# A change to a kernel

A Trainium2 kernel in raw Bass. Each change is traced through the code before it is run; then its result is given, and at the end why.

## The inputs

From the reference program:

~~~python
kernel_name = 'mk_seq_postln_d1_jaxref_r8_d7400a'
_drawn_inputs = setup_inputs
def setup_inputs(seed: int=0):
    np.random.seed(seed)
    _w = jnp.asarray
    def _L0_attn_setup():
        import jax, jax.numpy as jnp
        import numpy as np
        B, N, D, H = (8, 128, 128, 16)
        HD = D // H
        SCALE = HD ** (-0.5)
        key = jax.random.key(seed)
        k1, k2, k3, k4, k5 = jax.random.split(key, 5)
        return {'x': jax.random.normal(k1, (B, N, D), dtype=jnp.float32), 'qkv_w': jax.random.normal(k2, (3 * D, D), dtype=jnp.float32) * 0.02, 'qkv_b': jax.random.normal(k3, (3 * D,), dtype=jnp.float32) * 0.02, 'fc_w': jax.random.normal(k4, (D, D), dtype=jnp.float32) * 0.02, 'fc_b': jax.random.normal(k5, (D,), dtype=jnp.float32) * 0.02}
    _L0_attn_in = _L0_attn_setup()
    def _L0_ffn_setup():
        import jax, jax.numpy as jnp
        import numpy as np
        D_IN, D_HID = (128, 512)
        def _ternary(key, shape):
            return jax.random.randint(key, shape, -1, 2).astype(jnp.float32)
        def _tlin(x, w, s):
            return jnp.einsum('bsi,oi->bso', x, w) * s
        key = jax.random.key(seed)
        ks = jax.random.split(key, 12)
        inv = lambda fan: 1.0 / np.sqrt(fan).astype(np.float32)
        return {'x': jax.random.normal(ks[0], (4, 256, D_IN), dtype=jnp.float32), 'w1_w': _ternary(ks[1], (D_HID, D_IN)), 'w1_s': jax.random.uniform(ks[2], (D_HID,), dtype=jnp.float32) * inv(D_IN), 'w2_w': _ternary(ks[3], (D_HID, D_IN)), 'w2_s': jax.random.uniform(ks[4], (D_HID,), dtype=jnp.float32) * inv(D_IN), 'h1_w': _ternary(ks[5], (D_HID, D_HID)), 'h1_s': jax.random.uniform(ks[6], (D_HID,), dtype=jnp.float32) * inv(D_HID), 'h2_w': _ternary(ks[7], (D_HID, D_HID)), 'h2_s': jax.random.uniform(ks[8], (D_HID,), dtype=jnp.float32) * inv(D_HID), 'w3_w': _ternary(ks[9], (D_IN, D_HID)), 'w3_s': jax.random.uniform(ks[10], (D_IN,), dtype=jnp.float32) * inv(D_HID)}
    _L0_ffn_in = _L0_ffn_setup()
    _d = {'L0_attn_x': _L0_attn_in['x'], 'L0_attn_qkv_w': _L0_attn_in['qkv_w'], 'L0_attn_qkv_b': _L0_attn_in['qkv_b'], 'L0_attn_fc_w': _L0_attn_in['fc_w'], 'L0_attn_fc_b': _L0_attn_in['fc_b'], 'L0_ffn_w1_w': _L0_ffn_in['w1_w'], 'L0_ffn_w1_s': _L0_ffn_in['w1_s'], 'L0_ffn_w2_w': _L0_ffn_in['w2_w'], 'L0_ffn_w2_s': _L0_ffn_in['w2_s'], 'L0_ffn_h1_w': _L0_ffn_in['h1_w'], 'L0_ffn_h1_s': _L0_ffn_in['h1_s'], 'L0_ffn_h2_w': _L0_ffn_in['h2_w'], 'L0_ffn_h2_s': _L0_ffn_in['h2_s'], 'L0_ffn_w3_w': _L0_ffn_in['w3_w'], 'L0_ffn_w3_s': _L0_ffn_in['w3_s']}
    _x0 = _d['L0_attn_x']
    _d['L0_attn_x'] = jax.random.normal(jax.random.fold_in(jax.random.key(seed), 1), (4, 512, 128), dtype=_x0.dtype)
    del _x0
    return _d
def setup_inputs(seed=0):
    import zlib
    import numpy as np
    out = dict(_drawn_inputs(seed))
    spreads = {}
    factors = {'L0_attn_qkv_w': 8.0,
     'L0_attn_qkv_b': 8.0,
     'L0_attn_fc_w': 8.0,
     'L0_attn_fc_b': 5.495,
     'L0_ffn_w1_w': 8.0,
     'L0_ffn_w1_s': 8.0,
     'L0_ffn_w2_w': 8.0,
     'L0_ffn_w2_s': 8.0,
     'L0_ffn_h1_w': 8.0,
     'L0_ffn_h1_s': 8.0,
     'L0_ffn_h2_w': 8.0,
     'L0_ffn_h2_s': 8.0,
     'L0_ffn_w3_w': 8.0,
     'L0_ffn_w3_s': 8.0}
    for name, (base, spread) in spreads.items():
        noise = np.random.default_rng([zlib.crc32(name.encode()), seed]).standard_normal(out[name].shape)
        drawn = base * np.exp(spread * noise) if base else spread * noise
        out[name] = jnp.asarray(drawn.astype(out[name].dtype))
    for name, factor in factors.items():
        out[name] = (out[name] * factor).astype(out[name].dtype)
    return out
~~~

## The kernel

This version passes the check below. Parts that the changes do not touch are left out, as marked.

~~~python
import numpy as np
import concourse.bass as bass
from concourse import mybir
from contextlib import ExitStack
def post_ln_block_kernel(
    nc: bass.Bass,
    x: bass.AP,
    qkv_w: bass.AP,
    qkv_b: bass.AP,
    fc_w: bass.AP,
    fc_b: bass.AP,
    w1_w: bass.AP,
    w1_s: bass.AP,
    w2_w: bass.AP,
    w2_s: bass.AP,
    h1_w: bass.AP,
    h1_s: bass.AP,
    h2_w: bass.AP,
    h2_s: bass.AP,
    w3_w: bass.AP,
    w3_s: bass.AP,
    out: bass.AP,
):
    F32, F32R, BF16 = mybir.dt.float32, mybir.dt.float32r, mybir.dt.bfloat16
    ALU = mybir.AluOpType
    ACT = mybir.ActivationFunctionType
    AX = mybir.AxisListType
    P = 128
    B, N, D = x.shape
    H = 16
    HD = D // H
    HID = w1_w.shape[0]
    SCALE = float(HD) ** -0.5
    EPS = 1e-5
    NT = N // P
    NK = HID // P
    GH = 4
    NG = H // GH
    GT = GH * NT
    BT = NG * GT
    NPART = 3
    SLOTS = 6
    SR = SLOTS * HD
    MROW = 96
    VW = 32
    FIRST_LEAD, FIRST_MT = 28, 20
    LEAD = 28
    TWO_ONES = float(np.array([0x3F803F80], np.uint32).view(np.float32)[0])
    WT = 3 + 2 * NK
    NS = 2
    NP = 8
    assert D == P and HID == 512 and N == 512 and H == 16
    with ExitStack() as ctx:
        def sb(name, shape, dt):
            return ctx.enter_context(nc.sbuf_tensor(name, shape, dt))
        def sem(name):
            return ctx.enter_context(nc.semaphore(name))
        def bank(name):
            return ctx.enter_context(nc.psum_tensor(name, [P, 512], F32))
        s_bank = [bank(f"s_bank{i}") for i in range(NS)]
        st_bank = [bank(f"st_bank{i}") for i in range(3)]
        pv_bank = bank("pv_bank")
        f_bank = [bank(f"f_bank{i}") for i in range(2)]
        t_bank = f_bank[1]
        t_bank16 = t_bank[:, :].bitcast(BF16)
        ident = sb("ident", [P, P], F32)
        ident16 = sb("ident16", [P, P], BF16)
        h1_nat = sb("h1_nat", [P, NK, HID], F32)
        work = sb("work", [P, 6, N], F32)
        y = sb("y", [P, NT, D], F32)
# ... lines 71 to 80 left out
        qkb = sb("qkb", [P, 2], F32)
# ... lines 82 to 86 left out
        x_in = sb("x_in", [P, NT, D], F32)
        x_res = sb("x_res", [P, NT, D], F32)
        xT = sb("xT", [P, N], F32)
        qk_f = [sb(f"qk_f{i}", [P, N], F32) for i in range(2)]
        qk_r = [sb(f"qk_r{i}", [P, N], F32) for i in range(2)]
        parts = [sb(f"parts{i}", [P, SLOTS, N], BF16) for i in range(2)]
        stack = [sb(f"stack{i}", [P, H, N], BF16) for i in range(2)]
        v_sb = sb("v_sb", [P, NT, H, VW], F32)
        negmax = sb("negmax", [P, 2, GH, NT], F32)
        mres = sb("mres", [P, GH, NT], F32)
        mparts = sb("mparts", [P, NPART, GH, NT], BF16)
        mT = sb("mT", [NPART * GH * NT, P], BF16)
        prob = sb("prob", [P, NP, N], F32)
        oT = sb("oT", [P, N], F32)
        rden = sb("rden", [P, NT * GH], F32)
# ... lines 102 to 117 left out
        ld_qkv, ld_qkb, ld_vb, ld_fcb, ld_x, ld_res, ld_w, ld_h, ld_w3, ld_s = (
            sem(n) for n in ("ld_qkv", "ld_qkb", "ld_vb", "ld_fcb", "ld_x", "ld_res", "ld_w", "ld_h", "ld_w3", "ld_s"))
        st_out = sem("st_out")
        ids, ones, zeros, vzero = sem("ids"), sem("ones"), sem("zeros"), sem("vzero")
        ps_wq, ev_wq = sem("ps_wq"), sem("ev_wq")
        ps_wt, hi_wt, ev_wt = sem("ps_wt"), sem("hi_wt"), sem("ev_wt")
        ps_xT, ev_xT = sem("ps_xT"), sem("ev_xT")
        ps_qk, ev_qk = sem("ps_qk"), sem("ev_qk")
        qk_step, qk_parts = ([sem(f"{n}{i}") for i in range(2)] for n in ("qk_step", "qk_parts"))
        ps_v, ev_v = sem("ps_v"), sem("ev_v")
        rep = [sem(f"rep{h}") for h in range(H)]
        ps_s, ev_s = sem("ps_s"), sem("ev_s")
        m_step, m_parts, ps_mT, ev_mT = (sem(n) for n in ("m_step", "m_parts", "ps_mT", "ev_mT"))
        mrow = [sem(f"mrow{j}") for j in range(NG)]
        ps_st, ev_st, ps_pv = sem("ps_st"), sem("ev_st"), sem("ps_pv")
# ... lines 133 to 143 left out
        def wait(eng, s, value):
            if not isinstance(value, int) or value > 0:
                eng.wait_ge(s, value)
        PLACE = {
# ... lines 148 to 174 left out
            "xT_in": [5],
            "qk": [6, 8],
            "qk_in": [8, 9],
            "split": [10, 12, 11, 12, 13, 14, 14, 15],
            "spread": [16, 32, 48, 3],
            "wt": [17, 21, 25, 29, 33, 37, 41, 46, 49, 52, 57],
            "wt_hi": [18, 22, 26, 30, 34, 38, 43, 47, 50, 55, 58],
# ... lines 182 to 185 left out
        LN_STEPS = 5
        def order(s):
            now, nxt, prev = s < B, s + 1 < B, s >= 1
            at = {}
            def put(name, n, cost, *item):
                at.setdefault(PLACE[name][n], []).append((cost, item))
# ... lines 192 to 239 left out
            if nxt:
# ... lines 241 to 243 left out
                    put("qk", i, 0.9, "qk", i)
                for i in range(2):
                    put("qk_in", i, 0, "qk_in", i)
                for k in range(4):
                    for i in range(2):
                        put("split", 2 * k + i, 0, "split", k, i)
                for j in range(NG - 1):
                    put("spread", j, 0, "spread", j)
            if s == 0:
# ... lines 253 to 285 left out
            return placed
        def prologue():
            return ([("xT",), ("xT_in",), ("qk", 0), ("qk", 1), ("qk_in", 0), ("qk_in", 1)]
                    + [("split", k, i) for i in range(2) for k in range(4)] + [("spread", j) for j in range(2)]
                    + [("v",)] + [("s", m) for m in range(GT)] + [("m_split", 0)] + [("s", m) for m in range(GT, FIRST_MT)]
                    + [("mT", 0), ("mT_in", 0)] + [("s", m) for m in range(FIRST_MT, FIRST_LEAD)] + [("v_in",)]
                    + [("spread", j) for j in range(2, NG)])
        def program(slots):
            for s in slots:
                for it in (order(s) if s >= 0 else prologue()):
                    yield s, it
        ALL = range(-1, B + 1)
        last_banks = [s_bank[0:2] + st_bank[:2], f_bank + [pv_bank, st_bank[2]]]
        def w1_bank(s, k):
            return last_banks[0][k] if s == B else f_bank[0]
        def w2_bank(s, k):
            return last_banks[1][k] if s == B else f_bank[1]
        def h_bank(s, layer, k):
            return last_banks[layer][k] if s == B else f_bank[k % 2]
        block = ctx.enter_context(nc.Block())
        @block.sync
        def _(sp):
            sp.dma_start(x_in[:, :, :], x[0].rearrange("(t p) c -> p t c", p=P)).then_inc(ld_x, 16)
            sp.dma_start(qkv_nat, qkv_w.rearrange("(t p) c -> p t c", p=P)).then_inc(ld_qkv, 16)
            sp.dma_start(fc_nat, fc_w).then_inc(ld_qkv, 16)
            qkv_bh = qkv_b.rearrange("(h k d) -> k h d", k=3, d=HD)
            for i in range(2):
                sp.dma_start(qkb[:, i:i + 1], qkv_bh[i]).then_inc(ld_qkb, 16)
            def more_loads():
                for i, w in enumerate((w1_w, w2_w)):
                    sp.dma_start(w_nat[:, i, :, :], w.rearrange("(t p) c -> p t c", p=P)).then_inc(ld_w, 16)
                for i, w in enumerate((h1_w, h2_w)):
                    sp.dma_start(h_nat[i], w.rearrange("(t p) c -> p t c", p=P)).then_inc(ld_h, 16)
                sp.dma_start(w3_nat, w3_w).then_inc(ld_w3, 16)
                sp.dma_start(x_res[:, :, :], x[0].rearrange("(t p) c -> p t c", p=P)).then_inc(ld_res, 16)
                for t in range(NT):
                    sp.dma_start(fcb[:, t, :], fc_b.partition_broadcast(P)).then_inc(ld_fcb, 16)
                sp.dma_start(s3[:, :], w3_s.unsqueeze(1)).then_inc(ld_s, 16)
                for i, w in enumerate((w1_s, w2_s, h1_s, h2_s)):
                    sp.dma_start(hs[:, i, :], w.rearrange("(k p) -> p k", p=P),
                                 allow_slow_non_contiguous=True).then_inc(ld_s, 16)
            for t in range(NT):
                sp.dma_start(vb[:, t, :].rearrange("p (h d) -> p h d", d=HD),
                             qkv_bh[2].partition_broadcast(P)).then_inc(ld_vb, 16)
            def spread(b, j):
                if b == 0:
                    wait(sp, ones, 2 * (j + 1))
                    wait(sp, zeros, 2 * (j + 1))
                wait(sp, ps_st, BT * (b - 1) + GT * (j + 1))
                for i in range(2):
                    wait(sp, qk_parts[i], b + 1)
                    for h in range(GH * j, GH * (j + 1)):
                        sp.dma_start(stack[i][0:SR, h, :],
                                     parts[i][HD * h:HD * h + HD, :, :]).then_inc(rep[h], 16)
            for s, it in program(ALL):
                if it[0] == "xT_in" and s + 2 < B:
                    wait(sp, ps_xT, s + 2)
                    sp.dma_start(x_in[:, :, :], x[s + 2].rearrange("(t p) c -> p t c", p=P)).then_inc(ld_x, 16)
                elif it[0] == "spread":
                    j = it[1]
                    spread(s if s >= 0 and j == NG - 1 else s + 1, j)
                elif it[0] == "mT_in":
                    g = NG * s + it[1] if s >= 0 else 0
                    wait(sp, ev_mT, g + 1)
                    j = it[1] % NG
                    sp.dma_start(stack[0][MROW:MROW + NPART, GH * j:GH * (j + 1), :], mT[:, :]).then_inc(mrow[j], 16)
                    if s == -1:
                        more_loads()
                elif it[0] == "ln" and it[1] == 2 and it[2] % 2 == 0 and s < B:
                    wait(sp, ln_step, 8 * (s - 1) + 1)
                    sp.dma_start(x_res[:, :, :], x[s].rearrange("(t p) c -> p t c", p=P)).then_inc(ld_res, 16)
                elif it[0] == "ln" and it[1] == 4 and it[2] % 2 == 1:
                    b = it[2] // 2
                    wait(sp, y_ok, b + 1)
                    sp.dma_start(out[b].rearrange("(t p) c -> p t c", p=P), y[:, :, :]).then_inc(st_out, 16)
            sp.wait_ge(st_out, 16 * B)
        @block.tensor
        def _(pe):
            def transpose4(dst, src):
                for t in range(4):
                    last = nc.tensor.transpose(dst[:, t * P:(t + 1) * P], src(t), ident[:, :])
                return last
            pe.wait_ge(ids, 4)
            pe.wait_ge(ld_qkv, 32)
            for t in range(3):
                nc.tensor.transpose(f_bank[0][:, t * P:(t + 1) * P], qkv_nat[:, t, :], ident[:, :])
            nc.tensor.transpose(f_bank[0][:, 3 * P:4 * P], fc_nat, ident[:, :]).then_inc(ps_wq, 1)
            def scores_q(m, b):
                j, c, qt = m // GT, (m % GT) // NT, m % NT
                h = GH * j + c
                if qt == 0:
                    wait(pe, rep[h], 16 * 2 * (b + 1))
                wait(pe, ev_s, b * BT + m + 1 - NS)
                nc.tensor.matmul(s_bank[(b * BT + m) % NS][:, :], stack[0][0:MROW, h, qt * P:(qt + 1) * P],
                                 stack[1][0:MROW, h, :], start=True, stop=True).then_inc(ps_s, 1)
            def scores_k(n, b):
                j, kt, c = n // GT, (n % GT) // GH, n % GH
                h = GH * j + c
                if n % GT == 0:
                    wait(pe, mrow[j], 16 * (b + 1))
                wait(pe, ev_st, b * BT + n - 2)
                nc.tensor.matmul(st_bank[(b * BT + n) % 3][:, :], stack[1][:, h, kt * P:(kt + 1) * P], stack[0][:, h, :], start=True, stop=True).then_inc(ps_st, 1)
            def pv(g, kt):
                wait(pe, ev_st, (NT * g + kt + 1) * GH)
                if kt == 0:
                    wait(pe, ev_pv, g)
                    wait(pe, ev_v, g // NG + 1)
                j = g % NG
                for c in range(GH):
                    last = nc.tensor.matmul(pv_bank[VW * c:VW * c + VW, :], v_sb[:, kt, GH * j + c, :],
                                            prob[:, (GH * kt + c) % NP, :], start=kt == 0, stop=kt == NT - 1)
                last.then_inc(ps_pv, 1)
            def split_mm(dst, lefts, rights, first, last):
                pairs = [(w, v) for w in lefts for v in rights]
                for n, (w, v) in enumerate(pairs):
                    mm = nc.tensor.matmul(dst, w, v, start=first and n == 0, stop=last and n == len(pairs) - 1)
                return mm
            def step(s, it, wparts):
# ... lines 404 to 427 left out
                elif what == "v":
# ... lines 429 to 434 left out
                    else:
                        wait(pe, ev_qk, 1)
                    for t in range(NT):
                        last = nc.tensor.matmul(f_bank[0][:, t * P:(t + 1) * P], xT[:, t * P:(t + 1) * P],
                                                qkvT[:, 2, :], start=True, stop=True)
                    last.then_inc(ps_v, 1)
                elif what == "mT":
                    g = NG * s + it[1] if s >= 0 else 0
                    wait(pe, m_parts, g + 1)
                    if g < 2:
                        wait(pe, ev_qk, 2 * (g + 1))
                    elif s >= 1 and it[1] == 3:
                        wait(pe, ev_h, NK * (2 * s - 1))
                    else:
                        wait(pe, ev_oT, g - 1)
                    nc.tensor.transpose(t_bank16[0:NPART * GT, 0:P],
                                        mparts[:, :, :, :].rearrange("p m c t -> p (m c t)"), ident16[:, :]).then_inc(ps_mT, 1)
                elif what == "oT":
                    g = NG * s + it[1]
                    wait(pe, ev_pv, g + 1)
                    j = it[1]
                    if j == -1 and s + 1 < B:
                        wait(pe, ev_qk, 2 * (s + 2))
                    elif j == -1:
                        wait(pe, ln_step, 8 * (s - 2) + 5)
# ... lines 460 to 603 left out
        def wt_dst(u, part):
            if u < 2:
                return w12T[part][:, u, :]
            if u < 2 + 2 * NK:
                return hT[part][:, u - 2, :]
            return w3T[part][:, :, :].rearrange("p k c -> p (k c)")
        @block.scalar
        def _(act):
            act.wait_ge(ids, 4)
            nc.scalar.activation(warm[:, :], ident[:, 0:1], ACT.Exp)
            act.wait_ge(ld_qkb, 32)
            for s, it in program(ALL):
                what = it[0]
                if what == "st":
                    r = GT * it[1] + it[2]
                    n = BT * s + r
                    if n % GH == 0:
                        wait(act, ps_pv, n // GH - 1)
                    act.wait_ge(ps_st, n + 1)
                    nc.scalar.activation(prob[:, r % NP, :], st_bank[n % 3][:, :], ACT.Exp, scale=SCALE).then_inc(ev_st, 1)
                elif what == "xT_in":
                    act.wait_ge(ps_xT, s + 2)
                    if s >= 0:
                        act.wait_ge(ps_v, s + 1)
                    nc.scalar.activation(xT[:, :], t_bank[:, :], ACT.Copy).then_inc(ev_xT, 1)
                elif what == "qk_in":
                    b, i = s + 1, it[1]
                    act.wait_ge(ps_qk, 2 * b + i + 1)
                    wait(act, qk_parts[i], b)
                    nc.scalar.activation(qk_f[i][:, :], f_bank[i][:, :], ACT.Identity, bias=qkb[:, i:i + 1]).then_inc(ev_qk, 1)
                elif what == "mT_in":
                    g = NG * s + it[1] if s >= 0 else 0
                    act.wait_ge(ps_mT, g + 1)
                    if g:
                        act.wait_ge(mrow[(g - 1) % NG], 16 * ((g - 1) // NG + 1))
                    nc.scalar.activation(mT[:, :], t_bank16[0:NPART * GT, 0:P], ACT.Copy).then_inc(ev_mT, 1)
                elif what == "oT_in":
                    g = NG * s + it[1]
                    act.wait_ge(ps_pv, NT * (g + 1))
                    wait(act, ps_oT, g)
                    nc.scalar.activation(oT[:, :], pv_bank[:, :], ACT.Copy).then_inc(ev_pv, 1)
                elif what == "aT_in":
                    act.wait_ge(ps_aT, s)
                    wait(act, ps_fc, s - 1)
                    nc.scalar.activation(aT[:, :], t_bank[:, :], ACT.Copy).then_inc(ev_aT, 1)
                elif what == "w12":
                    k = it[1]
                    n = NK * (s - 1) + k
                    if n == 0:
                        act.wait_ge(ld_s, 16 * 5)
                    act.wait_ge(ps_w1, n + 1)
                    wait(act, ev_w2, n - 1)
                    nc.scalar.activation(silu[:, k % 2, :], w1_bank(s, k)[:, :], ACT.Silu, scale=hs[:, 0, k:k + 1]).then_inc(ev_w1, 1)
                elif what == "h":
                    layer, k = it[1], it[2]
                    n = NK * (2 * (s - 1) + layer) + k
                    act.wait_ge(ps_h, n + 1)
                    wait(act, lo_g, n - 1)
                    nc.scalar.activation(gf[:, k % 2, :], h_bank(s, layer, k)[:, :], ACT.Gelu, scale=hs[:, 2 + layer, k:k + 1]).then_inc(ev_h, 1)
                elif what == "w3_in":
                    act.wait_ge(ps_w3, s)
                    wait(act, ps_w3T, s - 1)
                    src = last_banks[0][0] if s == B else f_bank[0]
                    nc.scalar.activation(mlpT[:, :], src[:, :], ACT.Copy, scale=s3[:, :]).then_inc(ev_w3, 1)
                elif what == "wt_hi":
                    u = it[1]
                    act.wait_ge(ps_wt, u + 1)
                    nc.scalar.activation(wt_dst(u, 0), f_bank[0][:, :], ACT.Copy).then_inc(hi_wt, 1)
        @block.vector
        def _(dve):
            def k_rows(j):
                rows = stack[1][:, GH * j:GH * (j + 1), :].rearrange("p h n -> p (h n)").bitcast(F32)
                nc.vector.memset(rows[32:64, :], 0.0).then_inc(ones, 1)
                nc.vector.memset(rows[64:P, :], TWO_ONES).then_inc(ones, 1)
            k_rows(0)
            k_rows(1)
            dve.wait_ge(ps_wq, 1)
            for i in range(3):
                nc.vector.tensor_copy(qkvT[:, i, :].rearrange("p (h d) -> p h d", d=HD),
                                      f_bank[0][:, 0:3 * D].rearrange("p (h k d) -> p k h d", k=3, d=HD)[:, i]).then_inc(ev_wq, 1)
            nc.vector.tensor_copy(fcT[:, :], f_bank[0][:, 3 * D:4 * D]).then_inc(ev_wq, 1)
            k_rows(2)
            k_rows(3)
            sums = t_bank[:, :].rearrange("p (a w) -> p a w", w=VW)
            def layernorm(k, count):
                b, second = count // 2, count % 2
                if k == 0 and not second:
                    dve.wait_ge(ps_fc, b + 1)
                    dve.wait_ge(resb, b + 1)
                    nc.vector.tensor_tensor(res[:, :, :].rearrange("p t c -> p (t c)"), f_bank[0][:, :],
                                            x_res[:, :, :].rearrange("p t c -> p (t c)"), ALU.add).then_inc(ln_step, 1)
                elif k == 0:
                    dve.wait_ge(ps_w3T, b + 1)
                    nc.vector.tensor_tensor(res[:, :, :].rearrange("p t c -> p (t c)"), t_bank[:, :],
                                            x1[:, :, :].rearrange("p t c -> p (t c)"), ALU.add).then_inc(ln_step, 1)
                elif k == 1:
                    dve.wait_ge(ln_step, 4 * count + 1)
                    for t in range(NT):
                        last = nc.vector.bn_stats(stats[:, t, :], res[:, t, :])
                    last.then_inc(ln_step, 1)
                elif k == 2:
                    dve.wait_ge(ln_step, 4 * count + 2)
                    for t in range(NT):
                        last = nc.vector.bn_aggr(mv[:, t, :], stats[:, t, :])
                    last.then_inc(ln_step, 1)
                elif k == 3:
                    dve.wait_ge(ln_step, 4 * count + 3)
                    nc.vector.tensor_scalar(rstd[:, 0, :], mv[:, :, 1], EPS, None, ALU.add).then_inc(ln_step, 1)
                else:
                    dve.wait_ge(rs_ok, count + 1)
                    if second:
                        wait(dve, st_out, 16 * b)
                    dst, done = ((x1, x1_ok), (y, y_ok))[second]
                    for t in range(NT):
                        last = nc.vector.tensor_scalar(dst[:, t, :], res[:, t, :], mv[:, t, 0:1], rstd[:, 1, t:t + 1],
                                                       ALU.subtract, ALU.mult)
                    last.then_inc(done, 1)
            def low_part(u):
                dve.wait_ge(ev_wt, u + 1)
                mx = nc.vector.tensor_reduce(wlow[:, u:u + 1], wt_dst(u, 1).bitcast(F32), AX.X, ALU.max,
                                             apply_absolute_value=True)
                if u == WT - 1:
                    mx.then_inc(lo_max, 1)
            for s, it in program(ALL):
                what = it[0]
                if what == "s":
                    mm = it[1]
                    m = BT * max(s, 0) + mm
                    c, qt = (m % GT) // NT, m % NT
                    g = m // GT
                    if m % GT == 0:
                        wait(dve, m_parts, g - 1)
                    dve.wait_ge(ps_s, m + 1)
                    nc.vector.tensor_reduce(negmax[:, g % 2, c, qt:qt + 1], s_bank[m % NS][:, :], AX.X,
                                            ALU.max, negate=True).then_inc(ev_s, 1)
                elif what == "split":
                    b, k, i = s + 1, it[1], it[2]
                    n = 2 * b + i
                    pt = parts[i]
                    A, Bs, C = ((0, 1, 2), (3, 4), 5) if i == 0 else ((0, 3, 5), (1, 4), 2)
                    if k == 0:
                        dve.wait_ge(ev_qk, n + 1)
                        if b:
                            for h in range(H):
                                dve.wait_ge(rep[h], 16 * 2 * b)
                        nc.vector.tensor_copy(pt[:, A[0], :], qk_f[i][:, :]).then_inc(qk_step[i], 1)
                    elif k == 1:
                        dve.wait_ge(qk_step[i], 3 * b + 1)
                        nc.vector.tensor_tensor(qk_r[i][:, :], qk_f[i][:, :], pt[:, A[0], :], ALU.subtract).then_inc(qk_step[i], 1)
                        for a in A[1:]:
                            nc.vector.tensor_copy(pt[:, a, :], pt[:, A[0], :])
                    elif k == 2:
                        dve.wait_ge(qk_step[i], 3 * b + 2)
                        nc.vector.tensor_copy(pt[:, Bs[0], :], qk_r[i][:, :]).then_inc(qk_step[i], 1)
                    else:
                        dve.wait_ge(qk_step[i], 3 * b + 3)
                        nc.vector.tensor_copy(pt[:, Bs[1], :], pt[:, Bs[0], :])
                        nc.vector.tensor_tensor(pt[:, C, :], qk_r[i][:, :], pt[:, Bs[0], :], ALU.subtract).then_inc(qk_parts[i], 1)
                elif what == "v_in":
                    b = max(s, 0)
                    dve.wait_ge(ps_v, b + 1)
                    if b == 0:
                        dve.wait_ge(ld_vb, 16 * NT)
                        dve.wait_ge(vzero, 2)
                    wait(dve, ps_pv, NG * NT * b)
                    nc.vector.tensor_tensor(v_sb[:, :, :, 0:HD].rearrange("p t h d -> p (t h) d"),
                                            f_bank[0][:, :].rearrange("p (a d) -> p a d", d=HD),
                                            vb[:, :, :].rearrange("p t (h d) -> p (t h) d", d=HD), ALU.add).then_inc(ev_v, 1)
                elif what == "oT_rec":
                    g = NG * s + it[1]
# ... lines 774 to 830 left out
                elif what == "wt_lo":
                    u = it[1]
                    dve.wait_ge(hi_wt, u + 1)
                    nc.vector.tensor_tensor(wt_dst(u, 1), f_bank[0][:, :], wt_dst(u, 0).bitcast(F32), ALU.subtract).then_inc(ev_wt, 1)
                    if u:
                        low_part(u - 1)
                elif what == "w_low":
# ... lines 838 to 840 left out
                    dve.wait_ge(ps_low, 1)
                    nc.vector.tensor_reduce(wflag[:, :], f_bank[0][0:1, 0:P], AX.X, ALU.max).then_inc(low_ok, 1)
        @block.gpsimd
        def _(pool):
            nc.gpsimd.memset(ident[:, :], 0.0).then_inc(ids, 1)
            nc.gpsimd.memset(ident16[:, :], 0.0).then_inc(ids, 1)
            pool.wait_ge(ids, 2)
            for m in (ident, ident16):
                nc.gpsimd.affine_select(out=m[:, :], in_=m[:, :], compare_op=ALU.not_equal, fill=1.0, base=0,
                                        pattern=[[-1, P]], channel_multiplier=1).then_inc(ids, 1)
            pool.wait_ge(ids, 4)
            for j in range(NG):
                rows = stack[0][:, GH * j:GH * (j + 1), :].rearrange("p h n -> p (h n)").bitcast(F32)
                wait(pool, zeros, 2 * j)
                nc.gpsimd.memset(rows[32:64, :], 0.0).then_inc(zeros, 1)
                pool.wait_ge(zeros, 2 * j + 1)
                nc.gpsimd.memset(rows[64:P, :], 0.0).then_inc(zeros, 1)
            pool.wait_ge(zeros, 2 * NG)
            nc.gpsimd.memset(v_sb[:, :, :, :], 0.0).then_inc(vzero, 1)
            pool.wait_ge(vzero, 1)
            nc.gpsimd.memset(v_sb[:, :, :, HD:HD + 1], 1.0).then_inc(vzero, 1)
            nc.gpsimd.memset(mhalf[:, :], -0.5).then_inc(vzero, 1)
            def inv_sqrt(count):
                pool.wait_ge(ln_step, 4 * count + 4)
                if count == 0:
                    pool.wait_ge(vzero, 3)
                nc.gpsimd.tensor_tensor(rstd[:, 1, :], rstd[:, 0, :], mhalf[:, :], ALU.pow).then_inc(rs_ok, 1)
            for s, it in program(ALL):
                what = it[0]
                if what == "ln" and it[1] == 3:
                    inv_sqrt(it[2])
                elif what == "m_split":
                    g = NG * s + it[1] if s >= 0 else 0
                    pool.wait_ge(ev_s, GT * (g + 1))
                    wait(pool, ps_mT, g)
                    nm = negmax[:, g % 2]
                    nc.gpsimd.tensor_copy(mparts[:, 0, :, :], nm).then_inc(m_step, 1)
                    pool.wait_ge(m_step, 3 * g + 1)
                    nc.gpsimd.tensor_tensor(mres[:, :, :], nm, mparts[:, 0, :, :], ALU.subtract).then_inc(m_step, 1)
                    pool.wait_ge(m_step, 3 * g + 2)
                    nc.gpsimd.tensor_copy(mparts[:, 1, :, :], mres[:, :, :]).then_inc(m_step, 1)
                    pool.wait_ge(m_step, 3 * g + 3)
                    nc.gpsimd.tensor_tensor(mparts[:, 2, :, :], mres[:, :, :], mparts[:, 1, :, :],
                                            ALU.subtract).then_inc(m_parts, 1)
                elif what == "pv" and it[1] == 1 and it[2] == 0 and s < B:
                    if s == 0:
                        pool.wait_ge(ld_fcb, 16 * NT)
                    pool.wait_ge(ld_res, 16 * (s + 1))
                    nc.gpsimd.tensor_tensor(x_res[:, :, :], x_res[:, :, :], x_res[:, :, :], ALU.add).then_inc(res2, 1)
                    pool.wait_ge(res2, s + 1)
                    nc.gpsimd.tensor_tensor(x_res[:, :, :], x_res[:, :, :], fcb[:, :, :], ALU.add).then_inc(resb, 1)
                elif what == "w12_hi" and s < B:
                    k = it[1]
                    n = NK * (s - 1) + k
                    pool.wait_ge(hi0, n + 1)
                    nc.gpsimd.tensor_tensor(act0[1][:, k, :], hf[:, k % 2, :], act0[0][:, k, :].bitcast(F32),
                                            ALU.subtract).then_inc(lo0, 1)
                elif what == "h" and s < B:
                    layer, k = it[1], it[2]
# ... lines 900 to 904 left out
_INS = ['L0_attn_x', 'L0_attn_qkv_w', 'L0_attn_qkv_b', 'L0_attn_fc_w', 'L0_attn_fc_b', 'L0_ffn_w1_w', 'L0_ffn_w1_s',
        'L0_ffn_w2_w', 'L0_ffn_w2_s', 'L0_ffn_h1_w', 'L0_ffn_h1_s', 'L0_ffn_h2_w', 'L0_ffn_h2_s', 'L0_ffn_w3_w',
        'L0_ffn_w3_s']
_OUTS = [((4, 512, 128), 'float32')]
def kernel(**inputs):
# ... lines 910 to 915 left out
    for name in _INS:
        a = _np.ascontiguousarray(inputs[name])
        arrays[f"in_{name}_dram"] = a
        args.append(nc.dram_tensor(f"in_{name}_dram", a.shape, _mybir.dt.from_np(a.dtype), kind="ExternalInput").ap())
    for i, (shape, dtype) in enumerate(_OUTS):
        dt = _mybir.dt.from_np(_np.dtype(dtype))
        args.append(nc.dram_tensor(f"out_{i}_dram", shape, dt, kind="ExternalOutput").ap())
# ... lines 923 to 927 left out
~~~

## The check

Each version is built for the chip and then run in the instruction-level simulator with its race detector on. The run must end, and the outputs must be finite and agree with the reference within bounds. A version can fail by a data race, a semaphore race, a deadlock, NaN or inf, wrong values, a read of memory that it has not written, or a refusal by the build. The simulator fills memory that was never written with NaN and refuses most reads of bytes that still belong to an earlier tile. The race detector takes semaphore waits and drains, with what follows from them, as order. Queue order serves between TensorE's matmuls and transposes, except in the row-tile case below; on another engine it does not order a compute instruction's write after an earlier compute instruction's read, whatever the distance. It also counts as data races, when nothing orders them, two engines on one PSUM bank and 32-partition quadrant, reads included; two matmuls from different row tiles of one tiling mode into one bank and quadrant; and two Pool instructions in which different Q7 cores both read or both write the same 16 partitions, the cores being counted from each operand's start partition. A wait on an engine's compute instruction covers its earlier compute instructions. Most reads of SBUF or PSUM bytes last written under another tensor's name are refused, padding included.

## Change 1, to the kernel above

~~~diff
--- before.py
+++ after.py
@@ -21,7 +21,7 @@
     w3_s: bass.AP,
     out: bass.AP,
 ):
-    F32, F32R, BF16 = mybir.dt.float32, mybir.dt.float32r, mybir.dt.bfloat16
+    F32, F32R = mybir.dt.float32, mybir.dt.float32r
     ALU = mybir.AluOpType
     ACT = mybir.ActivationFunctionType
     AX = mybir.AxisListType
@@ -38,14 +38,15 @@
     NG = H // GH
     GT = GH * NT
     BT = NG * GT
-    NPART = 3
-    SLOTS = 6
+    NPART = 2
+    SLOTS = 3
     SR = SLOTS * HD
-    MROW = 96
+    KR = SR + NPART
+    TR = 32
+    HI2, LO = (1, 2), (2, 1)
     VW = 32
     FIRST_LEAD, FIRST_MT = 28, 20
     LEAD = 28
-    TWO_ONES = float(np.array([0x3F803F80], np.uint32).view(np.float32)[0])
     WT = 3 + 2 * NK
     NS = 2
     NP = 8
@@ -62,9 +63,7 @@
         pv_bank = bank("pv_bank")
         f_bank = [bank(f"f_bank{i}") for i in range(2)]
         t_bank = f_bank[1]
-        t_bank16 = t_bank[:, :].bitcast(BF16)
         ident = sb("ident", [P, P], F32)
-        ident16 = sb("ident16", [P, P], BF16)
         h1_nat = sb("h1_nat", [P, NK, HID], F32)
         work = sb("work", [P, 6, N], F32)
         y = sb("y", [P, NT, D], F32)
@@ -87,15 +86,12 @@
         x_in = sb("x_in", [P, NT, D], F32)
         x_res = sb("x_res", [P, NT, D], F32)
         xT = sb("xT", [P, N], F32)
-        qk_f = [sb(f"qk_f{i}", [P, N], F32) for i in range(2)]
-        qk_r = [sb(f"qk_r{i}", [P, N], F32) for i in range(2)]
-        parts = [sb(f"parts{i}", [P, SLOTS, N], BF16) for i in range(2)]
-        stack = [sb(f"stack{i}", [P, H, N], BF16) for i in range(2)]
+        parts = [sb(f"parts{i}", [P, SLOTS, N], F32R) for i in range(2)]
+        stack = [sb(f"stack{i}", [P, 2, NG, N], F32R) for i in range(2)]
         v_sb = sb("v_sb", [P, NT, H, VW], F32)
         negmax = sb("negmax", [P, 2, GH, NT], F32)
-        mres = sb("mres", [P, GH, NT], F32)
-        mparts = sb("mparts", [P, NPART, GH, NT], BF16)
-        mT = sb("mT", [NPART * GH * NT, P], BF16)
+        mparts = sb("mparts", [P, NPART, GH, NT], F32R)
+        mT = sb("mT", [NPART * GH * NT, P], F32R)
         prob = sb("prob", [P, NP, N], F32)
         oT = sb("oT", [P, N], F32)
         rden = sb("rden", [P, NT * GH], F32)
@@ -118,14 +114,14 @@
         ld_qkv, ld_qkb, ld_vb, ld_fcb, ld_x, ld_res, ld_w, ld_h, ld_w3, ld_s = (
             sem(n) for n in ("ld_qkv", "ld_qkb", "ld_vb", "ld_fcb", "ld_x", "ld_res", "ld_w", "ld_h", "ld_w3", "ld_s"))
         st_out = sem("st_out")
-        ids, ones, zeros, vzero = sem("ids"), sem("ones"), sem("zeros"), sem("vzero")
+        ids, ones, vzero = sem("ids"), sem("ones"), sem("vzero")
         ps_wq, ev_wq = sem("ps_wq"), sem("ev_wq")
         ps_wt, hi_wt, ev_wt = sem("ps_wt"), sem("hi_wt"), sem("ev_wt")
         ps_xT, ev_xT = sem("ps_xT"), sem("ev_xT")
         ps_qk, ev_qk = sem("ps_qk"), sem("ev_qk")
-        qk_step, qk_parts = ([sem(f"{n}{i}") for i in range(2)] for n in ("qk_step", "qk_parts"))
+        qk_hi, qk_hi2 = ([sem(f"{n}{i}") for i in range(2)] for n in ("qk_hi", "qk_hi2"))
         ps_v, ev_v = sem("ps_v"), sem("ev_v")
-        rep = [sem(f"rep{h}") for h in range(H)]
+        rep = [sem(f"rep{j}") for j in range(NG)]
         ps_s, ev_s = sem("ps_s"), sem("ev_s")
         m_step, m_parts, ps_mT, ev_mT = (sem(n) for n in ("m_step", "m_parts", "ps_mT", "ev_mT"))
         mrow = [sem(f"mrow{j}") for j in range(NG)]
@@ -175,7 +171,6 @@
             "xT_in": [5],
             "qk": [6, 8],
             "qk_in": [8, 9],
-            "split": [10, 12, 11, 12, 13, 14, 14, 15],
             "spread": [16, 32, 48, 3],
             "wt": [17, 21, 25, 29, 33, 37, 41, 46, 49, 52, 57],
             "wt_hi": [18, 22, 26, 30, 34, 38, 43, 47, 50, 55, 58],
@@ -244,9 +239,6 @@
                     put("qk", i, 0.9, "qk", i)
                 for i in range(2):
                     put("qk_in", i, 0, "qk_in", i)
-                for k in range(4):
-                    for i in range(2):
-                        put("split", 2 * k + i, 0, "split", k, i)
                 for j in range(NG - 1):
                     put("spread", j, 0, "spread", j)
             if s == 0:
@@ -286,7 +278,7 @@
             return placed
         def prologue():
             return ([("xT",), ("xT_in",), ("qk", 0), ("qk", 1), ("qk_in", 0), ("qk_in", 1)]
-                    + [("split", k, i) for i in range(2) for k in range(4)] + [("spread", j) for j in range(2)]
+                    + [("spread", j) for j in range(2)]
                     + [("v",)] + [("s", m) for m in range(GT)] + [("m_split", 0)] + [("s", m) for m in range(GT, FIRST_MT)]
                     + [("mT", 0), ("mT_in", 0)] + [("s", m) for m in range(FIRST_MT, FIRST_LEAD)] + [("v_in",)]
                     + [("spread", j) for j in range(2, NG)])
@@ -328,15 +320,16 @@
                 sp.dma_start(vb[:, t, :].rearrange("p (h d) -> p h d", d=HD),
                              qkv_bh[2].partition_broadcast(P)).then_inc(ld_vb, 16)
             def spread(b, j):
-                if b == 0:
-                    wait(sp, ones, 2 * (j + 1))
-                    wait(sp, zeros, 2 * (j + 1))
-                wait(sp, ps_st, BT * (b - 1) + GT * (j + 1))
+                if b < 2:
+                    wait(sp, ones, b + 1)
+                wait(sp, ps_st, BT * (b - 2) + GT * (j + 1))
                 for i in range(2):
-                    wait(sp, qk_parts[i], b + 1)
-                    for h in range(GH * j, GH * (j + 1)):
-                        sp.dma_start(stack[i][0:SR, h, :],
-                                     parts[i][HD * h:HD * h + HD, :, :]).then_inc(rep[h], 16)
+                    wait(sp, ev_qk, 2 * b + i + 1)
+                    wait(sp, qk_hi2[i], b + 1)
+                    for c in range(GH):
+                        h = GH * j + c
+                        sp.dma_start(stack[i][TR * c:TR * c + SR, b % 2, j, :].bitcast(F32),
+                                     parts[i][HD * h:HD * h + HD, :, :].bitcast(F32)).then_inc(rep[j], 16)
             for s, it in program(ALL):
                 if it[0] == "xT_in" and s + 2 < B:
                     wait(sp, ps_xT, s + 2)
@@ -348,7 +341,9 @@
                     g = NG * s + it[1] if s >= 0 else 0
                     wait(sp, ev_mT, g + 1)
                     j = it[1] % NG
-                    sp.dma_start(stack[0][MROW:MROW + NPART, GH * j:GH * (j + 1), :], mT[:, :]).then_inc(mrow[j], 16)
+                    for p in range(NPART):
+                        sp.dma_start(stack[0][SR + p:P:TR, (g // NG) % 2, j, :].bitcast(F32),
+                                     mT[GT * p:GT * (p + 1), :].bitcast(F32)).then_inc(mrow[j], 16)
                     if s == -1:
                         more_loads()
                 elif it[0] == "ln" and it[1] == 2 and it[2] % 2 == 0 and s < B:
@@ -365,26 +360,27 @@
                 for t in range(4):
                     last = nc.tensor.transpose(dst[:, t * P:(t + 1) * P], src(t), ident[:, :])
                 return last
-            pe.wait_ge(ids, 4)
+            pe.wait_ge(ids, 2)
             pe.wait_ge(ld_qkv, 32)
             for t in range(3):
                 nc.tensor.transpose(f_bank[0][:, t * P:(t + 1) * P], qkv_nat[:, t, :], ident[:, :])
             nc.tensor.transpose(f_bank[0][:, 3 * P:4 * P], fc_nat, ident[:, :]).then_inc(ps_wq, 1)
             def scores_q(m, b):
-                j, c, qt = m // GT, (m % GT) // NT, m % NT
-                h = GH * j + c
-                if qt == 0:
-                    wait(pe, rep[h], 16 * 2 * (b + 1))
+                j, qt, c = m // GT, (m % GT) // GH, m % GH
+                rows = slice(TR * c, TR * c + SR)
+                if m % GT == 0:
+                    wait(pe, rep[j], 16 * 2 * GH * (b + 1))
                 wait(pe, ev_s, b * BT + m + 1 - NS)
-                nc.tensor.matmul(s_bank[(b * BT + m) % NS][:, :], stack[0][0:MROW, h, qt * P:(qt + 1) * P],
-                                 stack[1][0:MROW, h, :], start=True, stop=True).then_inc(ps_s, 1)
+                nc.tensor.matmul(s_bank[(b * BT + m) % NS][:, :], stack[0][rows, b % 2, j, qt * P:(qt + 1) * P],
+                                 stack[1][rows, b % 2, j, :], start=True, stop=True).then_inc(ps_s, 1)
             def scores_k(n, b):
                 j, kt, c = n // GT, (n % GT) // GH, n % GH
-                h = GH * j + c
+                rows = slice(TR * c, TR * c + KR)
                 if n % GT == 0:
-                    wait(pe, mrow[j], 16 * (b + 1))
+                    wait(pe, mrow[j], 16 * NPART * (b + 1))
                 wait(pe, ev_st, b * BT + n - 2)
-                nc.tensor.matmul(st_bank[(b * BT + n) % 3][:, :], stack[1][:, h, kt * P:(kt + 1) * P], stack[0][:, h, :], start=True, stop=True).then_inc(ps_st, 1)
+                nc.tensor.matmul(st_bank[(b * BT + n) % 3][:, :], stack[1][rows, b % 2, j, kt * P:(kt + 1) * P],
+                                 stack[0][rows, b % 2, j, :], start=True, stop=True).then_inc(ps_st, 1)
             def pv(g, kt):
                 wait(pe, ev_st, (NT * g + kt + 1) * GH)
                 if kt == 0:
@@ -447,8 +443,9 @@
                         wait(pe, ev_h, NK * (2 * s - 1))
                     else:
                         wait(pe, ev_oT, g - 1)
-                    nc.tensor.transpose(t_bank16[0:NPART * GT, 0:P],
-                                        mparts[:, :, :, :].rearrange("p m c t -> p (m c t)"), ident16[:, :]).then_inc(ps_mT, 1)
+                    nc.tensor.transpose(t_bank[0:NPART * GT, 0:P],
+                                        mparts[:, :, :, :].rearrange("p m c t -> p (m c t)").bitcast(F32),
+                                        ident[:, :]).then_inc(ps_mT, 1)
                 elif what == "oT":
                     g = NG * s + it[1]
                     wait(pe, ev_pv, g + 1)
@@ -609,7 +606,7 @@
             return w3T[part][:, :, :].rearrange("p k c -> p (k c)")
         @block.scalar
         def _(act):
-            act.wait_ge(ids, 4)
+            act.wait_ge(ids, 2)
             nc.scalar.activation(warm[:, :], ident[:, 0:1], ACT.Exp)
             act.wait_ge(ld_qkb, 32)
             for s, it in program(ALL):
@@ -629,14 +626,16 @@
                 elif what == "qk_in":
                     b, i = s + 1, it[1]
                     act.wait_ge(ps_qk, 2 * b + i + 1)
-                    wait(act, qk_parts[i], b)
-                    nc.scalar.activation(qk_f[i][:, :], f_bank[i][:, :], ACT.Identity, bias=qkb[:, i:i + 1]).then_inc(ev_qk, 1)
+                    if b:
+                        for j in range(NG):
+                            act.wait_ge(rep[j], 16 * 2 * GH * b)
+                    nc.scalar.activation(parts[i][:, 0, :], f_bank[i][:, :], ACT.Identity, bias=qkb[:, i:i + 1]).then_inc(qk_hi[i], 1)
                 elif what == "mT_in":
                     g = NG * s + it[1] if s >= 0 else 0
                     act.wait_ge(ps_mT, g + 1)
                     if g:
-                        act.wait_ge(mrow[(g - 1) % NG], 16 * ((g - 1) // NG + 1))
-                    nc.scalar.activation(mT[:, :], t_bank16[0:NPART * GT, 0:P], ACT.Copy).then_inc(ev_mT, 1)
+                        act.wait_ge(mrow[(g - 1) % NG], 16 * NPART * ((g - 1) // NG + 1))
+                    nc.scalar.activation(mT[:, :], t_bank[0:NPART * GT, 0:P], ACT.Copy).then_inc(ev_mT, 1)
                 elif what == "oT_in":
                     g = NG * s + it[1]
                     act.wait_ge(ps_pv, NT * (g + 1))
@@ -671,19 +670,11 @@
                     nc.scalar.activation(wt_dst(u, 0), f_bank[0][:, :], ACT.Copy).then_inc(hi_wt, 1)
         @block.vector
         def _(dve):
-            def k_rows(j):
-                rows = stack[1][:, GH * j:GH * (j + 1), :].rearrange("p h n -> p (h n)").bitcast(F32)
-                nc.vector.memset(rows[32:64, :], 0.0).then_inc(ones, 1)
-                nc.vector.memset(rows[64:P, :], TWO_ONES).then_inc(ones, 1)
-            k_rows(0)
-            k_rows(1)
             dve.wait_ge(ps_wq, 1)
             for i in range(3):
                 nc.vector.tensor_copy(qkvT[:, i, :].rearrange("p (h d) -> p h d", d=HD),
                                       f_bank[0][:, 0:3 * D].rearrange("p (h k d) -> p k h d", k=3, d=HD)[:, i]).then_inc(ev_wq, 1)
             nc.vector.tensor_copy(fcT[:, :], f_bank[0][:, 3 * D:4 * D]).then_inc(ev_wq, 1)
-            k_rows(2)
-            k_rows(3)
             sums = t_bank[:, :].rearrange("p (a w) -> p a w", w=VW)
             def layernorm(k, count):
                 b, second = count // 2, count % 2
@@ -729,36 +720,18 @@
                 if what == "s":
                     mm = it[1]
                     m = BT * max(s, 0) + mm
-                    c, qt = (m % GT) // NT, m % NT
+                    qt, c = (m % GT) // GH, m % GH
                     g = m // GT
                     if m % GT == 0:
                         wait(dve, m_parts, g - 1)
                     dve.wait_ge(ps_s, m + 1)
                     nc.vector.tensor_reduce(negmax[:, g % 2, c, qt:qt + 1], s_bank[m % NS][:, :], AX.X,
                                             ALU.max, negate=True).then_inc(ev_s, 1)
-                elif what == "split":
-                    b, k, i = s + 1, it[1], it[2]
-                    n = 2 * b + i
-                    pt = parts[i]
-                    A, Bs, C = ((0, 1, 2), (3, 4), 5) if i == 0 else ((0, 3, 5), (1, 4), 2)
-                    if k == 0:
-                        dve.wait_ge(ev_qk, n + 1)
-                        if b:
-                            for h in range(H):
-                                dve.wait_ge(rep[h], 16 * 2 * b)
-                        nc.vector.tensor_copy(pt[:, A[0], :], qk_f[i][:, :]).then_inc(qk_step[i], 1)
-                    elif k == 1:
-                        dve.wait_ge(qk_step[i], 3 * b + 1)
-                        nc.vector.tensor_tensor(qk_r[i][:, :], qk_f[i][:, :], pt[:, A[0], :], ALU.subtract).then_inc(qk_step[i], 1)
-                        for a in A[1:]:
-                            nc.vector.tensor_copy(pt[:, a, :], pt[:, A[0], :])
-                    elif k == 2:
-                        dve.wait_ge(qk_step[i], 3 * b + 2)
-                        nc.vector.tensor_copy(pt[:, Bs[0], :], qk_r[i][:, :]).then_inc(qk_step[i], 1)
-                    else:
-                        dve.wait_ge(qk_step[i], 3 * b + 3)
-                        nc.vector.tensor_copy(pt[:, Bs[1], :], pt[:, Bs[0], :])
-                        nc.vector.tensor_tensor(pt[:, C, :], qk_r[i][:, :], pt[:, Bs[0], :], ALU.subtract).then_inc(qk_parts[i], 1)
+                elif what == "qk_in":
+                    b, i = s + 1, it[1]
+                    dve.wait_ge(qk_hi[i], b + 1)
+                    nc.vector.scalar_tensor_tensor(parts[i][:, LO[i], :], f_bank[i][:, :], qkb[:, i:i + 1],
+                                                   parts[i][:, 0, :].bitcast(F32), ALU.add, ALU.subtract).then_inc(ev_qk, 1)
                 elif what == "v_in":
                     b = max(s, 0)
                     dve.wait_ge(ps_v, b + 1)
@@ -843,19 +816,11 @@
         @block.gpsimd
         def _(pool):
             nc.gpsimd.memset(ident[:, :], 0.0).then_inc(ids, 1)
-            nc.gpsimd.memset(ident16[:, :], 0.0).then_inc(ids, 1)
-            pool.wait_ge(ids, 2)
-            for m in (ident, ident16):
-                nc.gpsimd.affine_select(out=m[:, :], in_=m[:, :], compare_op=ALU.not_equal, fill=1.0, base=0,
-                                        pattern=[[-1, P]], channel_multiplier=1).then_inc(ids, 1)
-            pool.wait_ge(ids, 4)
-            for j in range(NG):
-                rows = stack[0][:, GH * j:GH * (j + 1), :].rearrange("p h n -> p (h n)").bitcast(F32)
-                wait(pool, zeros, 2 * j)
-                nc.gpsimd.memset(rows[32:64, :], 0.0).then_inc(zeros, 1)
-                pool.wait_ge(zeros, 2 * j + 1)
-                nc.gpsimd.memset(rows[64:P, :], 0.0).then_inc(zeros, 1)
-            pool.wait_ge(zeros, 2 * NG)
+            pool.wait_ge(ids, 1)
+            nc.gpsimd.affine_select(out=ident[:, :], in_=ident[:, :], compare_op=ALU.not_equal, fill=1.0, base=0,
+                                    pattern=[[-1, P]], channel_multiplier=1).then_inc(ids, 1)
+            for b in range(2):
+                nc.gpsimd.memset(stack[1][:, b, :, :].rearrange("p j n -> p (j n)").bitcast(F32), 1.0).then_inc(ones, 1)
             nc.gpsimd.memset(v_sb[:, :, :, :], 0.0).then_inc(vzero, 1)
             pool.wait_ge(vzero, 1)
             nc.gpsimd.memset(v_sb[:, :, :, HD:HD + 1], 1.0).then_inc(vzero, 1)
@@ -875,13 +840,13 @@
                     wait(pool, ps_mT, g)
                     nm = negmax[:, g % 2]
                     nc.gpsimd.tensor_copy(mparts[:, 0, :, :], nm).then_inc(m_step, 1)
-                    pool.wait_ge(m_step, 3 * g + 1)
-                    nc.gpsimd.tensor_tensor(mres[:, :, :], nm, mparts[:, 0, :, :], ALU.subtract).then_inc(m_step, 1)
-                    pool.wait_ge(m_step, 3 * g + 2)
-                    nc.gpsimd.tensor_copy(mparts[:, 1, :, :], mres[:, :, :]).then_inc(m_step, 1)
-                    pool.wait_ge(m_step, 3 * g + 3)
-                    nc.gpsimd.tensor_tensor(mparts[:, 2, :, :], mres[:, :, :], mparts[:, 1, :, :],
+                    pool.wait_ge(m_step, g + 1)
+                    nc.gpsimd.tensor_tensor(mparts[:, 1, :, :], nm, mparts[:, 0, :, :].bitcast(F32),
                                             ALU.subtract).then_inc(m_parts, 1)
+                elif what == "qk_in":
+                    b, i = s + 1, it[1]
+                    pool.wait_ge(qk_hi[i], b + 1)
+                    nc.gpsimd.tensor_copy(parts[i][:, HI2[i], :], parts[i][:, 0, :]).then_inc(qk_hi2[i], 1)
                 elif what == "pv" and it[1] == 1 and it[2] == 0 and s < B:
                     if s == 0:
                         pool.wait_ge(ld_fcb, 16 * NT)
~~~

### Trace

1. Hunks in order:
- Constants: BF16 and TWO_ONES go; NPART 3→2, SLOTS 6→3, SR 48→24; KR=26, TR=32, HI2=(1,2), LO=(2,1) arrive.
- `t_bank16` and `ident16` go.
- `qk_f`, `qk_r`, `mres` go; `parts`, `stack` (now two batch slots), `mparts`, `mT` become F32R.
- Semaphores: `zeros`, `qk_step`, `qk_parts` go; `qk_hi`, `qk_hi2` arrive; `rep` is per group.
- PLACE, order and prologue lose "split".
- SP: `spread` waits and targets; mT goes out in two DMAs.
- PE: row-tiled `scores_q`/`scores_k`, fp32 mT transpose, ids count.
- ACT: ids count, `qk_in`, `mT_in`.
- DVE: `k_rows` and split go, "s" index changes, `qk_in` arrives.
- Pool: ident, ones memset, `m_split`, `qk_in`.

2. Space. One `stack` was 16·512·2 = 16384 bytes per partition and is now 2·4·512·4 = 16384. One `parts` was 6·512·2 = 6144 and is 3·512·4 = 6144. The qk tensors free 8192, so growth is negative.

3. Does `ids` still reach its waits? Pool increments after the ident memset, waits for 1, then increments after affine_select: 2. PE and ACT wait for 2.

4. Are row layouts consistent? For head h=4j+c, source `parts[i][8h:8h+8,:,:]` is 8×3×512 and the target is 24×512, so row 32c+3d+slot. Query slots are hi, hi, lo; key slots are hi, lo, hi. The sum is hi·hi + hi·lo + lo·hi, the intended split without lo·lo. c=3 uses rows 96..119, and 96..121 in scores_k. Starts 0/32/64/96 are the row tile positions that the Trainium skill names.

5. mT layout. The transpose gives row 16p+4c+t and 128 columns. `stack[0][SR + p:P:TR, ...]` with p=0 names partitions 24, 56, 88, 120, four rows of 512; the source is 16×128. Flat order (c, t, query) matches. The partition step is in dim 0, which is the allowed place. Rows 24 and 25 in `stack[1]` hold 1.0 from the memset, so -max hi and lo are added; rows 26..31 are not read.

6. Who orders the ones? Pool's memset of slot b raises `ones` to b+1; `spread` waits `ones, b + 1` for b=0 and 1. PE waits `rep[j]` before reading, so that order carries to the constant rows. `stack[0]` needs no memset, since rows 0..25 of each strip all arrive by DMA.

7. Does double buffering overwrite live data? Batch 2, j=0 waits ps_st ≥ 64·0+16, all scores_k of batch 0 group 0, with scores_q of that group earlier on PE. Batch 3, j=3 waits 64+64=128, all batch 1. Batches 0 and 1 are first uses and the wait value is not positive. The mT DMA into the same slot follows that spread wait on SP. Closed by `wait(sp, ps_st, BT * (b - 2) + GT * (j + 1))`.

8. `rep[j]` gets 2·4·16=128 per batch; PE waits 128(b+1), matching `16 * 2 * GH`. Could a next batch's DMA fill an unfinished count? spread(b+1) needs ev_qk of b+1, which needs ACT's qk_hi, which ACT raises only after all four rep counts reached 128(b+1). No early fill.

9. `mrow[j]` gets 32 per batch; PE waits 32(b+1). ACT waits 32((g-1)//4+1) on the prior group before rewriting mT. Group 4 reuses mrow[0] only after ACT has passed mrow[0] at g=1. Both mT halves are therefore landed before the rewrite.

10. `parts` lifetimes. ACT writes slot 0 after rep of the prior batch. Pool and DVE wait `qk_hi[i] ≥ b+1`, so their writes to HI2 and LO inherit the rep order. Their earlier reads of slot 0 are covered too: SP waited qk_hi2 and ev_qk before the DMAs that rep counts. SP for i=1, b=0 waits ev_qk 2 and qk_hi2[1] 1. Pool and DVE write different slots and only read slot 0 together.

11. PSUM f_bank[i]: can ACT and DVE read at once? DVE waits qk_hi[i], raised by ACT's read. ev_qk now follows the DVE read, hence both reads, so PE's `wait(pe, ev_qk, 1)` and 2(g+1) are at least as strong as before. `qkb` has no direct DVE wait, but ACT waited ld_qkb 32 before qk_hi. The DVE instruction has one PSUM tensor and one SBUF tensor, a legal pair; its arithmetic is (f+bias)-hi.

12. Score banks across row tiles. scores_q m writes s_bank[m%2]; m=2 (strip 2) follows m=0 (strip 0) in bank 0 and waits ev_s ≥ 1, the DVE read of m=0. m=63 waits 62. scores_k n=3 waits ev_st 1, the read of n=0, in st_bank[0]. Different strips therefore never share a bank unordered. Neighbouring matmuls use different banks. ps_s and ps_st increments come from several row tiles; the Trainium skill's TensorE page says matmuls finish in program order, so the count names the right one.

13. DVE index: c=m%4, qt=(m%16)//4 equals scores_q's mapping; negmax[g%2,c,qt] is complete after 16. m_split waits ev_s 16(g+1), m_step g+1 (one increment per group), and ps_mT g before reusing mparts. Slot reuse at g=2 waits m_parts 1. Pool works on equal partition ranges, with a wait between write and read.

14. The mT transpose has fp32 input, identity and output; t_bank[0:32, 0:128] fits the bank. ACT's copy rounds values already rounded. The subtracted maximum cancels in the softmax, so its last bits matter little.

15. Deadlock? Every engine walks one list. ACT's qk_in for b=s+1 (places 8, 9) needs spread(s,3), at place 3 for s ≥ 1, and that needs ps_st only up to 64(s-1), besides ev_qk and qk_hi2 of batch s. In the prologue, SP's first spread needs ones 1, which Pool raises before its loop. All printed new waits point backwards.

16. Removed waits: `rep` and `qk_step` in split are replaced as in step 10; `zeros` guarded a memset that is gone. Parts of order and kernel, and some PE qk/v waits, are left out. They could have relied on an old ordering, but nothing printed shows it.

17. Weighing: no printed fault stands. The riskiest new access is DVE's read of f_bank[i] beside ACT's, closed by `dve.wait_ge(qk_hi[i], b + 1)`; next are the row-tiled writes, closed by the ev_s and ev_st waits. Residual risk is builder handling of F32R operands filled by bitcast DMA and memset. A pass is expected.

Verdict before the run: it passes the check (chance of passing: 77 in 100).

### Result

The version passed the check. It also gave the right result on a Trainium2 chip.

## Why change 1 passed

A near version was refused by the build:

~~~text
ValueError: only gpsimd can initiate dmas that cast (dtypes that differ, or float32r to float32r), but attempted to cast in_=AP(tensor=SBTensorHandle(name='parts0', shape=VecI64([128, 3, 512]), dtype=dt.float32r, base_partition=0, manual_sbuf_range=None, manual_base_name=None, donated_from=None), offset=0, ap=[[1536, 8], [512, 3], [1, 512]], const_val=None, runtime_checks=(), dep_tracking_offset=None) to out=AP(tensor=SBTensorHandle(name='stack0', shape=VecI64([128, 2, 4, 512]), dtype=dt.float32r, base_partition=0, manual_sbuf_range=None, manual_base_name=None, donated_from=None), offset=0, ap=[[4096, 24], [1, 512]], const_val=None, runtime_checks=(), dep_tracking_offset=None)
[cut]
~~~

From that version to this one:

~~~diff
--- before.py
+++ after.py
@@ -329,6 +329,6 @@
                     for c in range(GH):
                         h = GH * j + c
-                        sp.dma_start(stack[i][TR * c:TR * c + SR, b % 2, j, :],
-                                     parts[i][HD * h:HD * h + HD, :, :]).then_inc(rep[j], 16)
+                        sp.dma_start(stack[i][TR * c:TR * c + SR, b % 2, j, :].bitcast(F32),
+                                     parts[i][HD * h:HD * h + HD, :, :].bitcast(F32)).then_inc(rep[j], 16)
             for s, it in program(ALL):
                 if it[0] == "xT_in" and s + 2 < B:
@@ -343,6 +343,6 @@
                     j = it[1] % NG
                     for p in range(NPART):
-                        sp.dma_start(stack[0][SR + p:P:TR, (g // NG) % 2, j, :],
-                                     mT[GT * p:GT * (p + 1), :]).then_inc(mrow[j], 16)
+                        sp.dma_start(stack[0][SR + p:P:TR, (g // NG) % 2, j, :].bitcast(F32),
+                                     mT[GT * p:GT * (p + 1), :].bitcast(F32)).then_inc(mrow[j], 16)
                     if s == -1:
                         more_loads()
~~~

The easiest place to break was the set of copies that SP issues from `parts` to `stack`, and from `mT` to `stack[0]`. All three tensors are now `F32R`.

The Trainium skill's DMA page says that a float32r source is read as float32, so a float32r destination always casts. It also says that a casting DMA must be issued from GpSimd. The near version left both operands as float32r on `sp.dma_start`. The build refused it with "only gpsimd can initiate dmas that cast (dtypes that differ, or float32r to float32r)". The message names `parts0` to `stack0`, which is the `spread` copy. Page and message agree.

The `mT` copy breaks the same rule. The message does not name it, so that it would be refused on its own is likely, but not run.

`.bitcast(F32)` on both sides makes each one a plain float32 copy of the same bytes. The values need no rounding in the DMA, because compute instructions write them into float32r tensors first: `parts[i][:, 0, :]` by ScalarE, the second hi slot by Pool, the lo slot by VectorE, and `mT` by ScalarE. The old kernel's copies were bf16 to bf16, where no cast arose.

The simulator and chip passes show that the version as a whole works. The separate role of each wait was not run.

The trace in hindsight. The forecast was right. 

Steps 4 and 5 checked the row layout of the DMAs, and steps 7 to 12 closed the ordering of slots, counts and banks. The recounts hold: `rep[j]` gains 2·4·16 = 128 per batch, `mrow[j]` gains 32, and batch 3 with j=3 waits for 128.

The rule that the near version broke was never tested. Step 17 only lists "builder handling of F32R operands filled by bitcast DMA and memset" as residual risk. The result settles that doubt for this build, the memset included. Step 16 leaves open the unprinted parts of `order` and the PE waits; the pass shows no failure there.

To carry over. When a change turns SBUF tensors into float32r, check every DMA issued from SP or ACT that touches them: float32r to float32r counts as a cast, which only GpSimd may issue, while a float32 bitcast on both sides makes it a plain copy of values already rounded.
